# Second-layer-norm grouping and residual adds moved off GpSimd, and a single rotating PSUM schedule for the three FFN matmul stages

A Trainium2 kernel in raw Bass for eight cores, reviewed for correctness before it was run.

## The reference

~~~python
import numpy as np
import jax
import jax.numpy as jnp
def _softmax(x, axis=-1):
    return jax.nn.softmax(x, axis=axis)
def _gelu(x):
    return jax.nn.gelu(x, approximate=True)
def _silu(x):
    return jax.nn.silu(x)
def _sigmoid(x):
    return jax.nn.sigmoid(x)
def _layernorm(x, axis=-1, eps=1e-5):
    m = jnp.mean(x, axis=axis, keepdims=True)
    v = jnp.var(x, axis=axis, keepdims=True)
    return (x - m) / jnp.sqrt(v + eps)
def _scatter_add(tgt, idx, src, axis=0):
    return tgt.at[idx].add(src)
def _segment_sum(src, seg, n):
    return jax.ops.segment_sum(src, seg, n)
kernel_name = 'mk_seq_preln_d1_jaxref_1024_f5beac'
def setup_inputs(seed: int = 0):
    np.random.seed(seed)
    _w = jnp.asarray
    def _L0_attn_setup():
        import jax, jax.numpy as jnp
        import numpy as np
        HEADS = 16
        key = jax.random.key(seed)
        k0, k1, k2, k3 = jax.random.split(key, 4)
        B, S, E, D = (4, 2048, 1024, 64)
        return {'x': jax.random.normal(k0, (B, S, E), dtype=jnp.float32), 'Wq': jax.random.normal(k1, (E, D), dtype=jnp.float32) * E ** (-0.5), 'Wk': jax.random.normal(k2, (E, D), dtype=jnp.float32) * E ** (-0.5), 'Wv': jax.random.normal(k3, (E, D), dtype=jnp.float32) * E ** (-0.5)}
    _L0_attn_in = _L0_attn_setup()
    def _L0_ffn_setup():
        import jax, jax.numpy as jnp
        import numpy as np
        DIM = 1024
        def _reference_tuple_inner(x, W_r, W_k, W_v, mu_r, mu_k):
            B, T, C = x.shape
            x_prev = jnp.concatenate([jnp.zeros((B, 1, C), x.dtype), x[:, :-1, :]], axis=1)
            xr = mu_r * x + (1.0 - mu_r) * x_prev
            xk = mu_k * x + (1.0 - mu_k) * x_prev
            r = jax.nn.sigmoid(jnp.einsum('btc,dc->btd', xr, W_r))
            k = jnp.einsum('btc,dc->btd', xk, W_k)
            k_act = jnp.square(jax.nn.relu(k))
            out = r * jnp.einsum('btc,dc->btd', k_act, W_v)
            new_state = x[:, -1, :]
            return (out, new_state)
        key = jax.random.key(seed)
        ks = jax.random.split(key, 6)
        B, T, C = (8, 2048, DIM)
        x = jax.random.normal(ks[0], (B, T, C), dtype=jnp.float32)
        s = 1.0 / np.sqrt(C)
        W_r = jax.random.uniform(ks[1], (C, C), jnp.float32, -s, s)
        W_k = jax.random.uniform(ks[2], (C, C), jnp.float32, -s, s)
        W_v = jax.random.uniform(ks[3], (C, C), jnp.float32, -s, s)
        mu_r = jax.random.uniform(ks[4], (C,), jnp.float32)
        mu_k = jax.random.uniform(ks[5], (C,), jnp.float32)
        return {'x': x, 'W_r': W_r, 'W_k': W_k, 'W_v': W_v, 'mu_r': mu_r, 'mu_k': mu_k}
    _L0_ffn_in = _L0_ffn_setup()
    _d = {
        "L0_attn_x": _L0_attn_in["x"],
        "L0_attn_Wq": _L0_attn_in["Wq"],
        "L0_attn_Wk": _L0_attn_in["Wk"],
        "L0_attn_Wv": _L0_attn_in["Wv"],
        "L0_ffn_W_r": _L0_ffn_in["W_r"],
        "L0_ffn_W_k": _L0_ffn_in["W_k"],
        "L0_ffn_W_v": _L0_ffn_in["W_v"],
        "L0_ffn_mu_r": _L0_ffn_in["mu_r"],
        "L0_ffn_mu_k": _L0_ffn_in["mu_k"],
    }
    _x0 = _d["L0_attn_x"]
    _d["L0_attn_x"] = jax.random.normal(jax.random.fold_in(jax.random.key(seed), 1), (4, 4096, 1024), dtype=_x0.dtype)
    del _x0
    return _d
def reference(L0_attn_x, L0_attn_Wq, L0_attn_Wk, L0_attn_Wv, L0_ffn_W_r, L0_ffn_W_k, L0_ffn_W_v, L0_ffn_mu_r, L0_ffn_mu_k):
    def _L0_attn_ref(x, Wq, Wk, Wv):
        import jax, jax.numpy as jnp
        import numpy as np
        HEADS = 16
        q = x @ Wq
        k = x @ Wk
        v = x @ Wv
        att = jnp.einsum('bid,bkd->bik', q, k)
        att = jax.nn.softmax(att, axis=1)
        out = jnp.matmul(att, v)
        return jnp.tile(out, (1, 1, HEADS))
    def _L0_ffn_ref(x, W_r, W_k, W_v, mu_r, mu_k):
        import jax, jax.numpy as jnp
        import numpy as np
        DIM = 1024
        def _reference_tuple_inner(x, W_r, W_k, W_v, mu_r, mu_k):
            B, T, C = x.shape
            x_prev = jnp.concatenate([jnp.zeros((B, 1, C), x.dtype), x[:, :-1, :]], axis=1)
            xr = mu_r * x + (1.0 - mu_r) * x_prev
            xk = mu_k * x + (1.0 - mu_k) * x_prev
            r = jax.nn.sigmoid(jnp.einsum('btc,dc->btd', xr, W_r))
            k = jnp.einsum('btc,dc->btd', xk, W_k)
            k_act = jnp.square(jax.nn.relu(k))
            out = r * jnp.einsum('btc,dc->btd', k_act, W_v)
            new_state = x[:, -1, :]
            return (out, new_state)
        return _reference_tuple_inner(x, W_r, W_k, W_v, mu_r, mu_k)[0]
    x = L0_attn_x
    x = x + _L0_attn_ref(_layernorm(x, axis=-1), L0_attn_Wq, L0_attn_Wk, L0_attn_Wv)
    x = x + _L0_ffn_ref(_layernorm(x, axis=-1), L0_ffn_W_r, L0_ffn_W_k, L0_ffn_W_v, L0_ffn_mu_r, L0_ffn_mu_k)
    return x
~~~

## The kernel before

This version passed the check below.

Parts that the change does not touch are left out, as marked.

~~~python
import numpy as np
from contextlib import ExitStack
import concourse.bass as bass
import concourse.mybir as mybir
from concourse.bass_utils import run_bass_kernel_spmd
F32 = mybir.dt.float32
BF16 = mybir.dt.bfloat16
AF = mybir.ActivationFunctionType
ALU = mybir.AluOpType
AX = mybir.AxisListType
S = 4096
C = 1024
D = 64
CT = 8
KT = 32
TT = 32
TOWN = 16
EPS = 1e-5
RC = 1.0 / C
NPT = 16
NA = 8
NF2 = 20
NB = 64
FBLK = [1, 2, 3, 0]
LN2SEQ = [3] + list(range(4, 16)) + [0, 1, 2]
LN2OUT = [3, 4, 5, 6, 7, 0, 1, 2] + list(range(8, 16))
_PROGRAM_CACHE = {}
def unit_order():
    groups = [[], [], [], [], [], [], [], []]
# ... lines 30 to 55 left out
def build_program():
    nc = bass.Bass("TRN2", target_bir_lowering=False)
    x_in = nc.dram_tensor("x_in", [S, C], F32, kind="ExternalInput").ap()
    wqk_in = nc.dram_tensor("wqk_in", [128, 8 * 128], F32, kind="ExternalInput").ap()
    wv_in = nc.dram_tensor("wv_in", [128, 8 * D], F32, kind="ExternalInput").ap()
    wr_in = nc.dram_tensor("wr_in", [128, 8 * C], F32, kind="ExternalInput").ap()
    wk_in = nc.dram_tensor("wk_in", [128, 8 * C], F32, kind="ExternalInput").ap()
    wv2_in = nc.dram_tensor("wv2_in", [128, 8 * C], F32, kind="ExternalInput").ap()
    mu_in = nc.dram_tensor("mu_in", [128, 16], F32, kind="ExternalInput").ap()
    xh_in = nc.dram_tensor("xh_in", [128, 8], F32, kind="ExternalInput").ap()
    hmask_in = nc.dram_tensor("hmask_in", [128, 1], F32, kind="ExternalInput").ap()
    idsw_in = nc.dram_tensor("idsw_in", [128, 256], F32, kind="ExternalInput").ap()
    y_out = nc.dram_tensor("y_out", [2048, C], F32, kind="ExternalOutput").ap()
    groups = unit_order()
    units = [u for g in groups for u in g]
    NU = len(units)
# ... lines 72 to 107 left out
    with ctx:
        idsw = e(nc.sbuf_tensor("idsw", [128, 256], BF16))
        mu = e(nc.sbuf_tensor("mu", [128, 16], F32))
        hmask = e(nc.sbuf_tensor("hmask", [128, 1], F32))
        xh = e(nc.sbuf_tensor("xh", [128, 8], F32))
        onesf = e(nc.sbuf_tensor("onesf", [128, 128], F32))
        mhalf = e(nc.sbuf_tensor("mhalf", [128, 2], F32))
        dumb = e(nc.sbuf_tensor("dumb", [128, 4], F32))
        bnst = e(nc.sbuf_tensor("bnst", [128, 4, 12], F32))
        ag = e(nc.sbuf_tensor("ag", [128, TT, 2], F32))
        nmean = e(nc.sbuf_tensor("nmean", [128, TT], F32))
        vpe = e(nc.sbuf_tensor("vpe", [128, TT], F32))
        rstd = e(nc.sbuf_tensor("rstd", [128, TT], F32))
        so = e(nc.sbuf_tensor("so", [128, TOWN], F32))
        sp = e(nc.sbuf_tensor("sp", [128, TOWN], F32))
        nmean2 = e(nc.sbuf_tensor("nmean2", [128, TOWN], F32))
        vpe2 = e(nc.sbuf_tensor("vpe2", [128, TOWN], F32))
        rstd2 = e(nc.sbuf_tensor("rstd2", [128, TOWN], F32))
        nmr2 = e(nc.sbuf_tensor("nmr2", [128, TOWN], F32))
        negm = e(nc.sbuf_tensor("negm", [128, KT], F32))
        ellp = e(nc.sbuf_tensor("ellp", [128, KT * 8], F32))
        ell = e(nc.sbuf_tensor("ell", [128, KT], F32))
        rell = e(nc.sbuf_tensor("rell", [128, KT], F32))
        hx = e(nc.sbuf_tensor("hx", [128, 16], F32))
        hs = e(nc.sbuf_tensor("hs", [128, 8], F32))
        hz = e(nc.sbuf_tensor("hz", [128, 8], F32))
        junkL = e(nc.sbuf_tensor("junkL", [128, 3, 1024 + KT], BF16))
        vs = e(nc.sbuf_tensor("vs", [128, KT * D], BF16))
# ... lines 136 to 140 left out
        wqk_cm = [nc.sbuf_tensor("wqk", [128, 8, 128], BF16),
                  nc.sbuf_tensor("wv", [128, 8, D], BF16)]
        wqk, wv = opens(wqk_cm)
        closes(wqk_cm)
        xf_cm = [nc.sbuf_tensor("xf", [128, TOWN, D], F32)]
        xf, = [e(cm) for cm in xf_cm]
        p0_cm = [nc.sbuf_tensor("P0", [128, 16, 2048], BF16)]
        P0, = opens(p0_cm)
        closes(p0_cm)
        x1_cm = [nc.sbuf_tensor("x1", [128, TOWN, C], F32)]
        x1, = [e(cm) for cm in x1_cm]
        r1a_cm = [nc.sbuf_tensor("xst", [128, 8, C], F32),
                  nc.sbuf_tensor("zst", [128, 8, C], BF16),
                  nc.sbuf_tensor("zT", [128, 2, 8, 1024], BF16)]
        xst, zst, zT = opens(r1a_cm)
        closes(r1a_cm)
        r1b_cm = [nc.sbuf_tensor("wr", [128, 8, C], BF16),
                  nc.sbuf_tensor("wk", [128, 8, C], BF16),
                  nc.sbuf_tensor("wv2", [128, 8, C], BF16),
                  nc.sbuf_tensor("z1T", [128, 8, 1040], BF16)]
        wr, wk, wv2, z1T = [e(cm) for cm in r1b_cm]
        fold_cm = [nc.sbuf_tensor("fold", [128, 896], F32)]
        fold, = opens(fold_cm)
        closes(fold_cm)
        r1c_cm = [nc.sbuf_tensor("xr", [128, 8, 512], BF16),
                  nc.sbuf_tensor("z1", [128, 2, C], BF16),
                  nc.sbuf_tensor("z1k", [128, C], BF16),
                  nc.sbuf_tensor("fill1", [128, 448], F32)]
        xr, z1, z1k, _f1 = [e(cm) for cm in r1c_cm]
        r2a_cm = [nc.sbuf_tensor("qk1", [128, S], BF16),
                  nc.sbuf_tensor("qk2", [128, S], BF16),
                  nc.sbuf_tensor("Prot", [128, 4, 2048], BF16),
                  nc.sbuf_tensor("junk", [128, 3, 1024], BF16),
                  nc.sbuf_tensor("vT", [128, 2, 512], BF16),
                  nc.sbuf_tensor("v_sb", [128, 4, 2, 4, D], BF16)]
        qk1, qk2, Prot, junk, vT, v_sb = opens(r2a_cm)
        closes(r2a_cm)
        r2b_cm = [nc.sbuf_tensor("dxk", [128, 2, 8, 512], BF16),
                  nc.sbuf_tensor("rr", [128, 4, C], BF16),
                  nc.sbuf_tensor("ka", [128, 8, 512], BF16),
                  nc.sbuf_tensor("tmp", [128, C], F32),
                  nc.sbuf_tensor("out_tok", [128, TOWN, D], F32),
                  nc.sbuf_tensor("rl", [128, 2, 1024], BF16)]
# ... lines 184 to 186 left out
        F = [e(nc.psum_tensor(f"F{i}", [128, 1024], F32)) for i in range(2)]
        tx_cm = [nc.psum_tensor(f"tx{i}", [128, 8, 128], BF16) for i in range(2)]
        tx = opens(tx_cm)
        closes(tx_cm)
        F.append(e(nc.psum_tensor("F2", [128, 1024], F32)))
        tb_cm = [nc.psum_tensor(f"tb{i}", [128, 8, 128], BF16) for i in range(2)]
        tb = opens(tb_cm)
        closes(tb_cm)
        tf_cm = [nc.psum_tensor(f"tf{i}", [128, 512], F32) for i in range(2)]
        tf = opens(tf_cm)
        closes(tf_cm)
        acc = e(nc.psum_tensor("acc", [128, TOWN, D], F32))
        sem = lambda name: e(nc.semaphore(name))
        D_ID = sem("D_ID")
        D_WQK = sem("D_WQK")
        D_WV = sem("D_WV")
        D_C = sem("D_C")
        D_X = [sem(f"D_X{s}") for s in range(8)]
        D_ZT = [sem(f"D_ZT{s}") for s in range(8)]
        D_R = [sem(f"D_R{t}") for t in range(TOWN)]
        D_WR = sem("D_WR")
        D_WK = sem("D_WK")
        D_WV2 = sem("D_WV2")
        D_T2 = [sem(f"D_T2{i}") for i in range(2)]
        D_Y = sem("D_Y")
        V_C = sem("V_C")
        V_ST = sem("V_ST")
        G_ST = sem("G_ST")
        G_Z = sem("G_Z")
        P_T = sem("P_T")
        A_T = sem("A_T")
        V_T = sem("V_T")
        P_QK = sem("P_QK")
        V_QK = sem("V_QK")
        P_SW = sem("P_SW")
        V_SW = sem("V_SW")
        P_V = sem("P_V")
        V_V = sem("V_V")
        P_VT = sem("P_VT")
        V_VT = sem("V_VT")
        P_MX = sem("P_MX")
        V_MX = sem("V_MX")
        P_S = sem("P_S")
        A_EXP = sem("A_EXP")
        V_VS = sem("V_VS")
        P_O = sem("P_O")
        A_TOK = sem("A_TOK")
        G_XF = sem("G_XF")
        V_X1 = sem("V_X1")
        G_X1 = sem("G_X1")
        V_ST2 = sem("V_ST2")
        R_ST2 = sem("R_ST2")
        V_NM = sem("V_NM")
        A_SD = sem("A_SD")
        A_Z1 = sem("A_Z1")
        P_T2 = sem("P_T2")
        V_T2 = sem("V_T2")
        A_T2 = sem("A_T2")
        G_C0 = sem("G_C0")
        V_D = sem("V_D")
        V_XR = sem("V_XR")
        V_XK = sem("V_XK")
        P_R = sem("P_R")
        A_SIG = sem("A_SIG")
        P_K = sem("P_K")
        A_RL = sem("A_RL")
        A_KA = sem("A_KA")
        P_F = sem("P_F")
        V_TMP = sem("V_TMP")
        V_Y = sem("V_Y")
        P_H = sem("P_H")
        V_H = sem("V_H")
        G_H = sem("G_H")
        block = e(nc.Block())
        def own_p(kt):
            return P0[:, kt, :] if kt < 16 else Prot[:, kt % 4, :]
        zt_n = lambda i: 16 * ((i - NPT) // 8 + 1)
        def vkt(kt):
            return v_sb[:, kt // 8, (kt // 4) % 2, kt % 4, :]
        c_blk = lambda q: 16 + 512 * (FBLK[q] % 2)
        xr_n = lambda q, j: 8 + j if q == 0 else 2 * q + 10 + j // 2
        xk_n = lambda q: 8 + q
        LN2GRP = [(3, 8), (8, 16), (0, 3)]
        ln2_grp = lambda t_: 0 if 3 <= t_ < 8 else 1 if t_ >= 8 else 2
        x1_n = lambda q, j: 2 + 4 * q + j
        NP2 = 3
        GX1 = {1: 1, 3: 2, 4: 3}
        vx1_n = lambda s: s + 1 - sum(p < s for p in GX1)
        t2_n = lambda s: 16 * ((s - NP2) // 2 + 1)
        @block.sync
        def _(sy):
# ... lines 278 to 304 left out
            for i in range(24, TT):
                turn_z(i)
            for t_ in range(TOWN):
                sy.wait_ge(P_O, out_pos[t_] + 1)
                sy.dma_start(out=x1[:, t_, :],
                             in_=x_in[t_ * 128:(t_ + 1) * 128, :]).then_inc(D_R[t_], 16)
            for s in range(NP2, 5):
                c0 = 16 + 128 * (LN2SEQ[s] % 8)
                sy.wait_ge(A_Z1, s + 1)
                sy.dma_start_transpose(out=z1T[:, :, c0:c0 + 128],
                                       in_=z1[:, s % 2, :]).then_inc(D_T2[s % 2], 16)
            for q in range(4):
# ... lines 317 to 331 left out
                for j in range(4):
                    t_ = 4 * FBLK[q] + j
                    for h in range(2 if 4 * q + j == 15 else 1):
                        cs = slice(512 * h, 512 * h + 512) if 4 * q + j == 15 else slice(0, C)
                        sy.wait_ge(V_Y, 4 * q + j + 1 + h)
                        sy.dma_start(out=y_out[t_ * 128:(t_ + 1) * 128, cs],
                                     in_=x1[:, t_, cs]).then_inc(D_Y, 16)
            sy.wait_ge(D_Y, 16 * (TOWN + 1))
        @block.gpsimd
        def _(g):
# ... lines 342 to 346 left out
            def scale(a, w, n):
# ... lines 348 to 350 left out
                g.tensor_scalar(vpe[:, a:a + w], ag[:, a:a + w, 1], EPS, None,
                                ALU.add).then_inc(G_ST, 1)
                g.wait_ge(G_ST, 3 * n + 2)
                g.tensor_tensor(rstd[:, a:a + w], vpe[:, a:a + w],
# ... lines 355 to 357 left out
            def apply(i):
                if NPT <= i - 8:
                    g.wait_ge(D_ZT[i % 8], zt_n(i - 8))
                elif i >= 8:
                    g.wait_ge(P_T, i - 7)
                g.tensor_scalar(zst[:, i % 8, :], xst[:, i % 8, :],
                                nmean[:, i:i + 1], rstd[:, i:i + 1],
                                ALU.add, ALU.mult).then_inc(G_Z, 1)
            for h in range(TT // 2):
                scale(2 * h, 2, h)
# ... lines 368 to 375 left out
            g.dma_start(out=wr[:, :, :].rearrange("p a b -> p (a b)"),
                        in_=wr_in).then_inc(D_WR, 16)
            for t_ in range(TOWN):
                g.wait_ge(D_R[t_], 16)
                n = 4 * t_
                g.tensor_tensor(fold[:, 0:512], x1[:, t_, 0:512], x1[:, t_, 512:1024],
                                ALU.add).then_inc(G_XF, 1)
                g.wait_ge(G_XF, n + 1)
                g.tensor_tensor(fold[:, 512:768], fold[:, 0:256], fold[:, 256:512],
                                ALU.add).then_inc(G_XF, 1)
                g.wait_ge(G_XF, n + 2)
                g.tensor_tensor(fold[:, 768:896], fold[:, 512:640], fold[:, 640:768],
                                ALU.add).then_inc(G_XF, 1)
                g.wait_ge(G_XF, n + 3)
                g.tensor_tensor(xf[:, t_, :], fold[:, 768:832], fold[:, 832:896],
                                ALU.add).then_inc(G_XF, 1)
                if t_ == 4:
                    g.dma_start(out=wk[:, :, :].rearrange("p a b -> p (a b)"),
                                in_=wk_in).then_inc(D_WK, 16)
                if t_ == 8:
                    g.dma_start(out=wv2[:, :, :].rearrange("p a b -> p (a b)"),
                                in_=wv2_in).then_inc(D_WV2, 16)
            g.wait_ge(A_TOK, 1)
            for s in GX1:
                t_ = LN2SEQ[s]
                g.wait_ge(G_XF, 4 * t_ + 4)
                g.tensor_tensor(
                    x1[:, t_, :], x1[:, t_, :],
                    bass.AP(out_tok, t_ * D, [[TOWN * D, 128], [0, 16], [1, D]]),
                    ALU.add).then_inc(G_X1, 1)
            for i in (1, 2):
                a, b = LN2GRP[i]
                g.wait_ge(V_ST2, 7 * i + 6)
                g.wait_ge(R_ST2, i)
                g.tensor_tensor(rstd2[:, a:b], vpe2[:, a:b],
                                bass.AP(mhalf, 0, [[2, 128], [0, b - a]]),
                                ALU.pow).then_inc(R_ST2, 1)
            g.wait_ge(D_T2[0], t2_n(4))
            g.wait_ge(V_XK, xk_n(0))
            g.tensor_copy(z1T[:, :, 15:16], z1T[:, :, 1039:1040]).then_inc(G_C0, 1)
            g.wait_ge(V_H, 7)
            g.tensor_tensor(hs[:, 4:5], hs[:, 3:4], mhalf[:, 0:1], ALU.pow).then_inc(G_H, 1)
        @block.vector
        def _(v):
# ... lines 420 to 432 left out
            def t_evac(i):
                v.wait_ge(P_T, i + 1)
                v.tensor_copy(zT[:, i // 8, :, (i % 8) * 128:(i % 8 + 1) * 128],
                              tx[i % 2][:, :, :]).then_inc(V_T, 1)
            def qk_evac(n):
                v.wait_ge(P_QK, n + 1)
# ... lines 439 to 525 left out
            for kt in range(KT):
# ... lines 527 to 532 left out
                v.tensor_scalar(vs[:, kt * D:(kt + 1) * D], vkt(kt),
                                rell[:, kt:kt + 1], None, ALU.mult).then_inc(V_VS, 1)
            def ln2_x1(s):
                t_ = LN2SEQ[s]
                v.wait_ge(D_R[t_], 16)
                v.wait_ge(G_XF, 4 * t_ + 4)
                v.tensor_tensor(
                    x1[:, t_, :], x1[:, t_, :],
                    bass.AP(out_tok, t_ * D, [[TOWN * D, 128], [0, 16], [1, D]]),
                    ALU.add).then_inc(V_X1, 1)
            def ln2_stats(i):
                a, b = LN2GRP[i]
# ... lines 545 to 551 left out
                v.scalar_tensor_tensor(w, xf[:, a:b, :], 0.125, o,
                                       ALU.mult, ALU.add).then_inc(V_ST2, 1)
                v.wait_ge(V_ST2, n + 1)
                v.scalar_tensor_tensor(od, bass.AP(so, a, [[TOWN, 128], [1, b - a], [0, D]]),
                                       -1.0 / D, o, ALU.mult, ALU.add).then_inc(V_ST2, 1)
                v.wait_ge(V_ST2, n + 3)
                v.tensor_tensor(w, w, od, ALU.mult).then_inc(V_ST2, 1)
                v.wait_ge(V_ST2, n + 4)
                v.reduce_sum(sp[:, a:b], w, axis=AX.X).then_inc(V_ST2, 1)
                v.wait_ge(V_ST2, n + 5)
                v.scalar_tensor_tensor(vpe2[:, a:b], sp[:, a:b], 1.0 / D, vpe[:, a:b],
                                       ALU.mult, ALU.add).then_inc(V_ST2, 1)
                v.scalar_tensor_tensor(nmean2[:, a:b], so[:, a:b], -1.0 / D, ag[:, a:b, 0],
                                       ALU.mult, ALU.subtract).then_inc(V_ST2, 1)
            def ln2_shift(i):
                a, b = LN2GRP[i]
                if i == 0:
                    v.wait_ge(A_SD, 1)
                    v.reciprocal(rstd2[:, a:b], vpe2[:, a:b]).then_inc(R_ST2, 1)
                v.wait_ge(V_ST2, 7 * i + 7)
                v.wait_ge(R_ST2, i + 1)
                v.tensor_tensor(nmr2[:, a:b], nmean2[:, a:b], rstd2[:, a:b],
                                ALU.mult).then_inc(V_NM, 1)
            def mix_d(c0, w, o, q, n_d):
                v.tensor_tensor(dxk[:, q % 2, :, o:o + w], z1T[:, :, c0:c0 + w],
                                z1T[:, :, c0 - 1:c0 + w - 1], ALU.subtract).then_inc(V_D, 1)
                v.wait_ge(V_D, n_d)
            def mix_r(c0, w, o, q):
                for ct in range(CT):
                    ins = v.scalar_tensor_tensor(
                        xr[:, ct, o:o + w], dxk[:, q % 2, ct, o:o + w], mu[:, ct:ct + 1],
                        z1T[:, ct, c0 - 1:c0 + w - 1], ALU.mult, ALU.add)
                    if ct == CT - 1 or q == 0 and o == 0:
                        ins.then_inc(V_XR, 1)
            def mix_k(q):
                c0 = c_blk(q)
                v.wait_ge(V_XR, xr_n(q, 3))
                for ct in range(CT):
                    ins = v.scalar_tensor_tensor(
                        dxk[:, q % 2, ct, :], dxk[:, q % 2, ct, :], mu[:, 8 + ct:9 + ct],
                        z1T[:, ct, c0 - 1:c0 + 511], ALU.mult, ALU.add)
                    if ct == CT - 1 or q == 0:
                        ins.then_inc(V_XK, 1)
            v.wait_ge(A_TOK, 1)
            v.wait_ge(G_XF, 4 * 8)
            ln2_stats(0)
            ln2_shift(0)
            v.wait_ge(P_H, 2)
            v.tensor_copy(hs[:, 7:8], F[0][:, 0:1]).then_inc(V_H, 1)
            ln2_x1(0)
            ln2_x1(2)
            v.wait_ge(P_T2, 1)
            v.tensor_copy(z1T[:, :, c_blk(0):c_blk(0) + 128], tx[1][:, :, :]).then_inc(V_T2, 1)
            v.wait_ge(P_T2, 2)
            v.tensor_copy(z1T[:, :, c_blk(0) - 1:c_blk(0)],
                          tx[0][:, :, 127:128]).then_inc(V_T2, 1)
            v.wait_ge(D_C, 48)
            v.wait_ge(V_T2, 2)
            mix_d(c_blk(0), 128, 0, 0, 1)
            mix_r(c_blk(0), 128, 0, 0)
            v.wait_ge(A_T2, 1)
            mix_d(c_blk(0) + 128, 128, 128, 0, 2)
            mix_r(c_blk(0) + 128, 128, 128, 0)
            v.wait_ge(D_T2[1], t2_n(3))
            mix_d(c_blk(0) + 256, 128, 256, 0, 3)
            mix_r(c_blk(0) + 256, 128, 256, 0)
            v.wait_ge(D_T2[0], t2_n(4))
            mix_d(c_blk(0) + 384, 128, 384, 0, 4)
            mix_r(c_blk(0) + 384, 128, 384, 0)
            for q in range(4):
                mix_k(q)
                if q == 1:
# ... lines 624 to 635 left out
                    v.scalar_tensor_tensor(hs[:, 3:4], hs[:, 6:7], EPS, hs[:, 2:3],
                                           ALU.add, ALU.subtract).then_inc(V_H, 1)
                if q == 0:
                    v.wait_ge(V_H, 1)
                    v.tensor_scalar(hx[:, 0:8], xh[:, :], hs[:, 7:8], None,
                                    ALU.add).then_inc(V_H, 1)
                    v.wait_ge(V_H, 2)
                    v.tensor_tensor(hx[:, 8:16], hx[:, 0:8], hx[:, 0:8],
                                    ALU.mult).then_inc(V_H, 1)
                    v.wait_ge(A_TOK, 3)
                    v.wait_ge(G_XF, 4 * TOWN)
                    ln2_stats(1)
                    ln2_x1(5)
                    ln2_shift(1)
                    ln2_x1(6)
                    ln2_x1(7)
                    ln2_x1(8)
                    ln2_stats(2)
                    ln2_shift(2)
                if q == 1:
                    for s in range(9, 13):
                        ln2_x1(s)
                if q == 2:
                    for s in range(13, 16):
                        ln2_x1(s)
                    v.wait_ge(G_H, 1)
                    v.tensor_scalar(hz[:, :], hx[:, 0:8], hs[:, 5:6], hs[:, 4:5],
                                    ALU.subtract, ALU.mult).then_inc(V_H, 1)
                    v.wait_ge(V_H, 8)
                    v.tensor_scalar(z1T[:, :, 15], hz[:, :], hmask[:, 0:1], None,
                                    ALU.mult).then_inc(V_H, 1)
                    v.wait_ge(V_H, 9)
                if q < 3:
# ... lines 669 to 672 left out
                    for h in range(2):
                        c0 = c_blk(q + 1) + 256 * h
                        for s in (x1_n(q + 1, 2 * h) - 1, x1_n(q + 1, 2 * h + 1) - 1):
                            v.wait_ge(D_T2[s % 2], t2_n(s))
# ... lines 677 to 679 left out
                for j in range(4):
                    t_ = 4 * FBLK[q] + j
                    v.wait_ge(P_F, 4 * q + j + 1)
                    v.wait_ge(A_SIG, 4 * q + j + 1)
                    if q or j:
                        v.wait_ge(V_Y, 4 * q + j)
                    if 4 * q + j < 15:
                        v.tensor_tensor(tmp[:, :], F[(8 + j) % 3][:, :], rr[:, j, :],
                                        ALU.mult).then_inc(V_TMP, 1)
                        v.wait_ge(V_TMP, 4 * q + j + 1)
                        v.tensor_tensor(x1[:, t_, :], x1[:, t_, :], tmp[:, :],
                                        ALU.add).then_inc(V_Y, 1)
                    else:
                        for h in range(2):
                            cs = slice(512 * h, 512 * h + 512)
                            v.wait_ge(P_F, 16 + h)
                            v.tensor_tensor(tmp[:, cs], F[(8 + j) % 3][:, cs], rr[:, j, cs],
                                            ALU.mult).then_inc(V_TMP, 1)
                            v.wait_ge(V_TMP, 16 + h)
                            v.tensor_tensor(x1[:, t_, cs], x1[:, t_, cs], tmp[:, cs],
                                            ALU.add).then_inc(V_Y, 1)
        @block.tensor
        def _(t):
            ident = idsw[:, 0:128]
            swap = idsw[:, 128:256]
            def T(i):
                t.wait_ge(G_Z, i + 1)
                if i - 2 >= NA:
                    t.wait_ge(V_T, i - 1 - NA)
                elif i >= 2:
                    t.wait_ge(A_T, i - 1)
                for ct in range(CT):
                    ins = t.transpose(tx[i % 2][:, ct, :],
                                      zst[:, i % 8, ct * 128:(ct + 1) * 128], ident)
                ins.then_inc(P_T, 1)
            def QK(n):
                if n == 0:
                    t.wait_ge(D_WQK, 16)
                if n < 2:
                    t.wait_ge(A_T, 4 * n + 4)
                elif n < 4:
                    t.wait_ge(V_T, 4 * n + 4 - NA)
                else:
                    for i in range(4 * n, 4 * n + 4):
                        t.wait_ge(D_ZT[i % 8], zt_n(i))
                if n >= 1:
                    t.wait_ge(V_MX, n)
                for ct in range(CT):
                    ins = t.matmul(tf[0][:, :], wqk[:, ct, :],
                                   zT[:, (n // 2) % 2, ct, (n % 2) * 512:(n % 2 + 1) * 512],
                                   start=(ct == 0), stop=(ct == CT - 1),
                                   skip_group_check=True)
                ins.then_inc(P_QK, 1)
            def SW(n):
                t.wait_ge(V_QK, n + 1)
# ... lines 735 to 740 left out
            def MX(n):
# ... lines 742 to 746 left out
                for a in range(4):
                    kt = 4 * n + a
                    ins = t.matmul(tf[0][:, a * 128:(a + 1) * 128],
                                   kk[h, kt * 128:(kt + 1) * 128], qq[h, 0:512:4],
                                   start=True, stop=True, skip_group_check=True,
                                   tile_position=(64 if n else 0, 0))
                ins.then_inc(P_MX, 1)
            def VP(sc):
                if sc == 0:
                    t.wait_ge(D_WV, 16)
                t.wait_ge(V_SW, 2 * sc + 2)
                for ct in range(CT):
                    for h in range(2):
# ... lines 760 to 763 left out
                        if ct == CT - 1:
                            ins.then_inc(P_V, 1)
            def VT(sc):
                t.wait_ge(V_V, sc + 1)
                for m in range(4):
                    ins = t.transpose(tb[1][:, m, :],
                                      vT[:, sc % 2, m * 128:(m + 1) * 128], ident)
                ins.then_inc(P_VT, 1)
            def fill(u_):
                kt, i0, w = units[u_]
# ... lines 774 to 787 left out
            def out_mm(kt):
                t.wait_ge(V_VS, 3 * kt + 3)
                for i, t_ in enumerate(LN2OUT):
# ... lines 791 to 794 left out
                    if i == 15 or kt == KT - 1 and i == 7:
                        ins.then_inc(P_O, 1)
            begun = 0
            def scores(n):
# ... lines 799 to 887 left out
            for kt in range(KT):
                for h in range(2):
                    ins = t.matmul(F[0][64 * h:64 * h + 64, 0:1],
                                   vs[:, kt * D:(kt + 1) * D],
                                   junkL[:, halo_unit[kt] % 3, 1054 - kt:1055 - kt],
# ... lines 893 to 895 left out
                    if kt == KT - 1:
                        ins.then_inc(P_H, 1)
            def T2(s, n, to):
                t.wait_ge(A_Z1, n)
                for ct in range(CT):
                    src = (z1k[:, ct * 128:(ct + 1) * 128] if s == 0
                           else z1[:, s % 2, ct * 128:(ct + 1) * 128])
                    ins = t.transpose(to[:, ct, :], src, ident)
                ins.then_inc(P_T2, 1)
            def R(q, j):
                if q == 0 and j == 0:
                    t.wait_ge(D_WR, 16)
                    t.wait_ge(V_H, 1)
                else:
                    t.wait_ge(V_XR, xr_n(q, j))
                if j < 3 and q >= 1:
                    t.wait_ge(V_TMP, 4 * (q - 1) + j + 2)
                if j == 3:
                    t.wait_ge(A_RL, 4 * q + 2)
                f = F[j % 3] if j < 3 else F[1]
                for ct in range(CT):
                    if q == 0 and j == 0:
                        t.wait_ge(V_XR, ct + 1)
                    for hh in range(2):
                        ins = t.matmul(f[:, hh * 512:(hh + 1) * 512],
                                       xr[:, ct, j * 128:(j + 1) * 128],
                                       wr[:, ct, hh * 512:(hh + 1) * 512],
                                       start=(ct == 0), stop=(ct == CT - 1),
                                       skip_group_check=True)
                ins.then_inc(P_R, 1)
            def K(q, k_):
                if q == 0 and k_ == 0:
                    t.wait_ge(D_WK, 16)
                else:
                    t.wait_ge(V_XK, xk_n(q) if q else 8)
                if k_ < 3:
                    t.wait_ge(A_SIG, 4 * q + k_ + 1)
                else:
                    t.wait_ge(A_RL, 4 * q + 1)
                for dd in range(2):
                    dt = 2 * k_ + dd
                    for ct in range(CT):
                        if q == 0 and k_ == 0 and dd == 0:
                            t.wait_ge(V_XK, ct + 1)
                        ins = t.matmul(F[k_ % 3][:, dd * 512:(dd + 1) * 512],
                                       wk[:, ct, dt * 128:(dt + 1) * 128],
                                       dxk[:, q % 2, ct, :],
                                       start=(ct == 0), stop=(ct == CT - 1),
                                       skip_group_check=True)
                ins.then_inc(P_K, 1)
            def V(q, j):
                if j == 0:
                    t.wait_ge(A_RL, 4 * q + 3)
                    t.wait_ge(A_KA, 4 * q + 4)
                    if q == 0:
                        t.wait_ge(D_WV2, 16)
                if j == 1:
                    t.wait_ge(A_RL, 4 * q + 4)
                if j == 2:
                    t.wait_ge(A_SIG, 4 * q + 4)
                if j == 3:
                    t.wait_ge(V_TMP, 4 * q + 1)
                last = 4 * q + j == 15
                for i in range(16):
                    dt, hh = (i % 8, i // 8) if last else (i // 2, i % 2)
                    ins = t.matmul(F[(8 + j) % 3][:, hh * 512:(hh + 1) * 512],
                                   ka[:, dt, j * 128:(j + 1) * 128],
                                   wv2[:, dt, hh * 512:(hh + 1) * 512],
                                   start=(dt == 0), stop=(dt == CT - 1),
                                   skip_group_check=True)
                    if i == 15 or last and i == 7:
                        ins.then_inc(P_F, 1)
            T2(1, 1, tx[1])
            T2(0, 2, tx[0])
            t.wait_ge(A_TOK, 3)
            T2(2, 3, tb[0])
            R(0, 0)
            R(0, 1)
            R(0, 2)
            for q in range(4):
                if q >= 1:
                    R(q, 0)
                    R(q, 1)
                    R(q, 2)
                for k_ in range(4):
                    K(q, k_)
                R(q, 3)
                V(q, 0)
                V(q, 1)
                V(q, 2)
                V(q, 3)
                if q == 0:
                    t.wait_ge(V_C, 2)
                    t.wait_ge(V_H, 3)
                    t.matmul(tf[1][:, 0:16], onesf[:, :], hx[:, :], start=True, stop=True,
                             skip_group_check=True).then_inc(P_H, 1)
        @block.scalar
        def _(sc):
            sc.wait_ge(V_C, 3)
            sc.activation(dumb[:, 1:2], dumb[:, 0:1], AF.Exp)
            def t_evac(i):
                sc.wait_ge(P_T, i + 1)
                sc.activation(zT[:, i // 8, :, (i % 8) * 128:(i % 8 + 1) * 128],
                              tx[i % 2][:, :, :], AF.Copy).then_inc(A_T, 1)
            def exps(u_):
                kt, i0, w = units[u_]
                if u_ in g_first:
                    sc.wait_ge(V_MX, g_first[u_] + 1)
                if i0 == 0 and kt >= 20:
                    sc.wait_ge(P_O, out_pos[kt - 4] + 1)
                if i0 < 2048:
                    dst = own_p(kt)[:, i0:i0 + w]
                elif i0 == 2048:
                    dst = junk[:, u_ % 3, :]
                else:
                    dst = junkL[:, u_ % 3, 31 - kt:31 - kt + 1024]
                sc.wait_ge(P_S, ps_after[u_])
# ... lines 1013 to 1017 left out
            for u_ in range(NU):
                exps(u_)
            sc.activation(dumb[:, 2:3], dumb[:, 0:1], AF.Sqrt)
            sc.wait_ge(P_O, KT)
            sc.activation(out_tok[:, 3:8, :], acc[:, 3:8, :], AF.Copy).then_inc(A_TOK, 1)
            sc.activation(out_tok[:, 0:3, :], acc[:, 0:3, :], AF.Copy).then_inc(A_TOK, 1)
            sc.wait_ge(P_O, KT + 1)
            sc.activation(out_tok[:, 8:16, :], acc[:, 8:16, :], AF.Copy).then_inc(A_TOK, 1)
            def ln2_apply(s):
                t_ = LN2SEQ[s]
                if s in GX1:
                    sc.wait_ge(G_X1, GX1[s])
                else:
                    sc.wait_ge(V_X1, vx1_n(s))
                sc.wait_ge(V_NM, ln2_grp(t_) + 1)
                if s == 3:
                    sc.wait_ge(P_T2, 1)
                elif s == 4:
                    sc.wait_ge(P_T2, 3)
                elif s > 4:
                    sc.wait_ge(D_T2[s % 2], t2_n(s - 2))
                sc.activation(z1k[:, :] if s == 0 else z1[:, s % 2, :], x1[:, t_, :],
                              AF.Identity,
                              bias=nmr2[:, t_:t_ + 1],
                              scale=rstd2[:, t_:t_ + 1]).then_inc(A_Z1, 1)
            def sig(q, j):
                sc.wait_ge(P_R, 4 * q + j + 1)
                if q >= 1:
                    sc.wait_ge(V_TMP, 4 * (q - 1) + j + 1)
                f = F[j % 3] if j < 3 else F[1]
                sc.activation(rr[:, j, :], f[:, :], AF.Sigmoid).then_inc(A_SIG, 1)
            def relu_sq(q, k_):
                sc.wait_ge(P_K, 4 * q + k_ + 1)
                sc.activation(rl[:, k_ % 2, :], F[k_ % 3][:, :], AF.Relu).then_inc(A_RL, 1)
                if q >= 1 and k_ == 0:
                    sc.wait_ge(P_F, 4 * q)
                sc.wait_ge(A_RL, 4 * q + k_ + 1)
                sc.activation(ka[:, 2 * k_:2 * k_ + 2, :].rearrange("p a b -> p (a b)"),
                              rl[:, k_ % 2, :], AF.Square).then_inc(A_KA, 1)
            sc.wait_ge(V_ST2, 6)
            sc.activation(vpe2[:, 3:8], vpe2[:, 3:8], AF.Sqrt).then_inc(A_SD, 1)
            ln2_apply(1)
            ln2_apply(0)
            ln2_apply(2)
            ln2_apply(3)
            sc.wait_ge(P_T2, 3)
            sc.activation(z1T[:, :, c_blk(0) + 128:c_blk(0) + 256], tb[0][:, :, :],
                          AF.Copy).then_inc(A_T2, 1)
            ln2_apply(4)
            sig(0, 0)
            sig(0, 1)
            sig(0, 2)
            for q in range(4):
                if q >= 1:
                    sig(q, 0)
                    sig(q, 1)
                    sig(q, 2)
                nx = [x1_n(q + 1, j) - 1 for j in range(4)] if q < 3 else []
                if nx:
                    ln2_apply(nx[0])
# ... lines 1078 to 1083 left out
                relu_sq(q, 2)
                if nx and nx[3] < 16:
                    ln2_apply(nx[3])
                relu_sq(q, 3)
                sig(q, 3)
    return nc
def kernel(L0_attn_x, L0_attn_Wq, L0_attn_Wk, L0_attn_Wv,
           L0_ffn_W_r, L0_ffn_W_k, L0_ffn_W_v, L0_ffn_mu_r, L0_ffn_mu_k):
# ... lines 1092 to 1135 left out
~~~

## The change

The change puts every second-layer residual add on the Vector engine, widens the first layer-norm group to tiles 3 to 9, and moves one transpose evacuation to the Scalar engine. In the FFN it replaces the hand-assigned PSUM buffers with one list, `FSEQ`, that deals R, K and V units over `F[0..2]` in issue order and derives each reuse wait from the unit three places earlier. R of the next block is issued ahead of V of the current block, so that TensorE has work while Scalar and Vector drain.

~~~diff
--- before.py
+++ after.py
@@ -22,9 +22,9 @@
 NF2 = 20
 NB = 64
 FBLK = [1, 2, 3, 0]
 LN2SEQ = [3] + list(range(4, 16)) + [0, 1, 2]
-LN2OUT = [3, 4, 5, 6, 7, 0, 1, 2] + list(range(8, 16))
+LN2OUT = list(range(16))
 _PROGRAM_CACHE = {}
 def unit_order():
     groups = [[], [], [], [], [], [], [], []]
     for kt in range(4):
@@ -232,9 +232,8 @@
         P_O = sem("P_O")
         A_TOK = sem("A_TOK")
         G_XF = sem("G_XF")
         V_X1 = sem("V_X1")
-        G_X1 = sem("G_X1")
         V_ST2 = sem("V_ST2")
         R_ST2 = sem("R_ST2")
         V_NM = sem("V_NM")
         A_SD = sem("A_SD")
@@ -265,14 +264,22 @@
             return v_sb[:, kt // 8, (kt // 4) % 2, kt % 4, :]
         c_blk = lambda q: 16 + 512 * (FBLK[q] % 2)
         xr_n = lambda q, j: 8 + j if q == 0 else 2 * q + 10 + j // 2
         xk_n = lambda q: 8 + q
-        LN2GRP = [(3, 8), (8, 16), (0, 3)]
-        ln2_grp = lambda t_: 0 if 3 <= t_ < 8 else 1 if t_ >= 8 else 2
+        LN2GRP = [(3, 10), (10, 16), (0, 3)]
+        ln2_grp = lambda t_: 0 if 3 <= t_ < 10 else 1 if t_ >= 10 else 2
         x1_n = lambda q, j: 2 + 4 * q + j
         NP2 = 3
-        GX1 = {1: 1, 3: 2, 4: 3}
-        vx1_n = lambda s: s + 1 - sum(p < s for p in GX1)
+        X1SEQ = [1, 0, 2, 3, 4]
+        vx1_n = lambda s: (X1SEQ.index(s) if s < 5 else s) + 1
+        FSEQ = []
+        for q in range(4):
+            FSEQ += [("R", q, j) for j in range(1 if q else 0, 4 if q < 3 else 3)]
+            FSEQ += [("K", q, k_) for k_ in range(4)]
+            FSEQ += [("R", q + 1, 0) if q < 3 else ("R", 3, 3)]
+            FSEQ += [("V", q, j) for j in range(4)]
+        f_at = {p: i for i, p in enumerate(FSEQ)}
+        f_unit = lambda *p: F[f_at[p] % 3]
         t2_n = lambda s: 16 * ((s - NP2) // 2 + 1)
         @block.sync
         def _(sy):
             def load_x(i):
@@ -394,16 +401,8 @@
                                 in_=wk_in).then_inc(D_WK, 16)
                 if t_ == 8:
                     g.dma_start(out=wv2[:, :, :].rearrange("p a b -> p (a b)"),
                                 in_=wv2_in).then_inc(D_WV2, 16)
-            g.wait_ge(A_TOK, 1)
-            for s in GX1:
-                t_ = LN2SEQ[s]
-                g.wait_ge(G_XF, 4 * t_ + 4)
-                g.tensor_tensor(
-                    x1[:, t_, :], x1[:, t_, :],
-                    bass.AP(out_tok, t_ * D, [[TOWN * D, 128], [0, 16], [1, D]]),
-                    ALU.add).then_inc(G_X1, 1)
             for i in (1, 2):
                 a, b = LN2GRP[i]
                 g.wait_ge(V_ST2, 7 * i + 6)
                 g.wait_ge(R_ST2, i)
@@ -591,26 +590,28 @@
                         dxk[:, q % 2, ct, :], dxk[:, q % 2, ct, :], mu[:, 8 + ct:9 + ct],
                         z1T[:, ct, c0 - 1:c0 + 511], ALU.mult, ALU.add)
                     if ct == CT - 1 or q == 0:
                         ins.then_inc(V_XK, 1)
-            v.wait_ge(A_TOK, 1)
-            v.wait_ge(G_XF, 4 * 8)
+            v.wait_ge(A_TOK, 2)
+            v.wait_ge(G_XF, 4 * TOWN)
             ln2_stats(0)
+            ln2_x1(X1SEQ[0])
             ln2_shift(0)
+            ln2_x1(X1SEQ[1])
             v.wait_ge(P_H, 2)
             v.tensor_copy(hs[:, 7:8], F[0][:, 0:1]).then_inc(V_H, 1)
-            ln2_x1(0)
-            ln2_x1(2)
-            v.wait_ge(P_T2, 1)
-            v.tensor_copy(z1T[:, :, c_blk(0):c_blk(0) + 128], tx[1][:, :, :]).then_inc(V_T2, 1)
+            ln2_x1(X1SEQ[2])
+            ln2_x1(X1SEQ[3])
             v.wait_ge(P_T2, 2)
             v.tensor_copy(z1T[:, :, c_blk(0) - 1:c_blk(0)],
                           tx[0][:, :, 127:128]).then_inc(V_T2, 1)
             v.wait_ge(D_C, 48)
-            v.wait_ge(V_T2, 2)
+            v.wait_ge(A_T2, 1)
+            v.wait_ge(V_T2, 1)
             mix_d(c_blk(0), 128, 0, 0, 1)
             mix_r(c_blk(0), 128, 0, 0)
-            v.wait_ge(A_T2, 1)
+            ln2_x1(X1SEQ[4])
+            v.wait_ge(A_T2, 2)
             mix_d(c_blk(0) + 128, 128, 128, 0, 2)
             mix_r(c_blk(0) + 128, 128, 128, 0)
             v.wait_ge(D_T2[1], t2_n(3))
             mix_d(c_blk(0) + 256, 128, 256, 0, 3)
@@ -641,15 +642,14 @@
                                     ALU.add).then_inc(V_H, 1)
                     v.wait_ge(V_H, 2)
                     v.tensor_tensor(hx[:, 8:16], hx[:, 0:8], hx[:, 0:8],
                                     ALU.mult).then_inc(V_H, 1)
+                    ln2_x1(5)
+                    ln2_x1(6)
                     v.wait_ge(A_TOK, 3)
-                    v.wait_ge(G_XF, 4 * TOWN)
                     ln2_stats(1)
-                    ln2_x1(5)
+                    ln2_x1(7)
                     ln2_shift(1)
-                    ln2_x1(6)
-                    ln2_x1(7)
                     ln2_x1(8)
                     ln2_stats(2)
                     ln2_shift(2)
                 if q == 1:
@@ -683,18 +683,18 @@
                     v.wait_ge(A_SIG, 4 * q + j + 1)
                     if q or j:
                         v.wait_ge(V_Y, 4 * q + j)
                     if 4 * q + j < 15:
-                        v.tensor_tensor(tmp[:, :], F[(8 + j) % 3][:, :], rr[:, j, :],
+                        v.tensor_tensor(tmp[:, :], f_unit("V", q, j)[:, :], rr[:, j, :],
                                         ALU.mult).then_inc(V_TMP, 1)
                         v.wait_ge(V_TMP, 4 * q + j + 1)
                         v.tensor_tensor(x1[:, t_, :], x1[:, t_, :], tmp[:, :],
                                         ALU.add).then_inc(V_Y, 1)
                     else:
                         for h in range(2):
                             cs = slice(512 * h, 512 * h + 512)
                             v.wait_ge(P_F, 16 + h)
-                            v.tensor_tensor(tmp[:, cs], F[(8 + j) % 3][:, cs], rr[:, j, cs],
+                            v.tensor_tensor(tmp[:, cs], f_unit("V", q, j)[:, cs], rr[:, j, cs],
                                             ALU.mult).then_inc(V_TMP, 1)
                             v.wait_ge(V_TMP, 16 + h)
                             v.tensor_tensor(x1[:, t_, cs], x1[:, t_, cs], tmp[:, cs],
                                             ALU.add).then_inc(V_Y, 1)
@@ -901,19 +901,25 @@
                     src = (z1k[:, ct * 128:(ct + 1) * 128] if s == 0
                            else z1[:, s % 2, ct * 128:(ct + 1) * 128])
                     ins = t.transpose(to[:, ct, :], src, ident)
                 ins.then_inc(P_T2, 1)
+            def f_free(*p):
+                if f_at[p] >= 3:
+                    kind, q, i = FSEQ[f_at[p] - 3]
+                    if kind == "R":
+                        t.wait_ge(A_SIG, 4 * q + i + 1)
+                    elif kind == "K":
+                        t.wait_ge(A_RL, 4 * q + i + 1)
+                    else:
+                        t.wait_ge(V_TMP, 4 * q + i + 1)
             def R(q, j):
                 if q == 0 and j == 0:
                     t.wait_ge(D_WR, 16)
                     t.wait_ge(V_H, 1)
                 else:
                     t.wait_ge(V_XR, xr_n(q, j))
-                if j < 3 and q >= 1:
-                    t.wait_ge(V_TMP, 4 * (q - 1) + j + 2)
-                if j == 3:
-                    t.wait_ge(A_RL, 4 * q + 2)
-                f = F[j % 3] if j < 3 else F[1]
+                f_free("R", q, j)
+                f = f_unit("R", q, j)
                 for ct in range(CT):
                     if q == 0 and j == 0:
                         t.wait_ge(V_XR, ct + 1)
                     for hh in range(2):
@@ -927,39 +933,32 @@
                 if q == 0 and k_ == 0:
                     t.wait_ge(D_WK, 16)
                 else:
                     t.wait_ge(V_XK, xk_n(q) if q else 8)
-                if k_ < 3:
-                    t.wait_ge(A_SIG, 4 * q + k_ + 1)
-                else:
-                    t.wait_ge(A_RL, 4 * q + 1)
+                f_free("K", q, k_)
+                f = f_unit("K", q, k_)
                 for dd in range(2):
                     dt = 2 * k_ + dd
                     for ct in range(CT):
                         if q == 0 and k_ == 0 and dd == 0:
                             t.wait_ge(V_XK, ct + 1)
-                        ins = t.matmul(F[k_ % 3][:, dd * 512:(dd + 1) * 512],
+                        ins = t.matmul(f[:, dd * 512:(dd + 1) * 512],
                                        wk[:, ct, dt * 128:(dt + 1) * 128],
                                        dxk[:, q % 2, ct, :],
                                        start=(ct == 0), stop=(ct == CT - 1),
                                        skip_group_check=True)
                 ins.then_inc(P_K, 1)
             def V(q, j):
                 if j == 0:
-                    t.wait_ge(A_RL, 4 * q + 3)
                     t.wait_ge(A_KA, 4 * q + 4)
                     if q == 0:
                         t.wait_ge(D_WV2, 16)
-                if j == 1:
-                    t.wait_ge(A_RL, 4 * q + 4)
-                if j == 2:
-                    t.wait_ge(A_SIG, 4 * q + 4)
-                if j == 3:
-                    t.wait_ge(V_TMP, 4 * q + 1)
+                f_free("V", q, j)
+                f = f_unit("V", q, j)
                 last = 4 * q + j == 15
                 for i in range(16):
                     dt, hh = (i % 8, i // 8) if last else (i // 2, i % 2)
-                    ins = t.matmul(F[(8 + j) % 3][:, hh * 512:(hh + 1) * 512],
+                    ins = t.matmul(f[:, hh * 512:(hh + 1) * 512],
                                    ka[:, dt, j * 128:(j + 1) * 128],
                                    wv2[:, dt, hh * 512:(hh + 1) * 512],
                                    start=(dt == 0), stop=(dt == CT - 1),
                                    skip_group_check=True)
@@ -968,28 +967,29 @@
             T2(1, 1, tx[1])
             T2(0, 2, tx[0])
             t.wait_ge(A_TOK, 3)
             T2(2, 3, tb[0])
-            R(0, 0)
-            R(0, 1)
-            R(0, 2)
+            for j in range(4):
+                R(0, j)
             for q in range(4):
-                if q >= 1:
-                    R(q, 0)
-                    R(q, 1)
-                    R(q, 2)
                 for k_ in range(4):
                     K(q, k_)
-                R(q, 3)
-                V(q, 0)
-                V(q, 1)
-                V(q, 2)
-                V(q, 3)
+                if q < 3:
+                    R(q + 1, 0)
+                else:
+                    R(3, 3)
+                for j in range(4):
+                    V(q, j)
                 if q == 0:
                     t.wait_ge(V_C, 2)
                     t.wait_ge(V_H, 3)
                     t.matmul(tf[1][:, 0:16], onesf[:, :], hx[:, :], start=True, stop=True,
                              skip_group_check=True).then_inc(P_H, 1)
+                if q < 3:
+                    R(q + 1, 1)
+                    R(q + 1, 2)
+                if q < 2:
+                    R(q + 1, 3)
         @block.scalar
         def _(sc):
             sc.wait_ge(V_C, 3)
             sc.activation(dumb[:, 1:2], dumb[:, 0:1], AF.Exp)
@@ -1019,17 +1019,14 @@
                 exps(u_)
             sc.activation(dumb[:, 2:3], dumb[:, 0:1], AF.Sqrt)
             sc.wait_ge(P_O, KT)
             sc.activation(out_tok[:, 3:8, :], acc[:, 3:8, :], AF.Copy).then_inc(A_TOK, 1)
-            sc.activation(out_tok[:, 0:3, :], acc[:, 0:3, :], AF.Copy).then_inc(A_TOK, 1)
             sc.wait_ge(P_O, KT + 1)
             sc.activation(out_tok[:, 8:16, :], acc[:, 8:16, :], AF.Copy).then_inc(A_TOK, 1)
+            sc.activation(out_tok[:, 0:3, :], acc[:, 0:3, :], AF.Copy).then_inc(A_TOK, 1)
             def ln2_apply(s):
                 t_ = LN2SEQ[s]
-                if s in GX1:
-                    sc.wait_ge(G_X1, GX1[s])
-                else:
-                    sc.wait_ge(V_X1, vx1_n(s))
+                sc.wait_ge(V_X1, vx1_n(s))
                 sc.wait_ge(V_NM, ln2_grp(t_) + 1)
                 if s == 3:
                     sc.wait_ge(P_T2, 1)
                 elif s == 4:
@@ -1043,36 +1040,33 @@
             def sig(q, j):
                 sc.wait_ge(P_R, 4 * q + j + 1)
                 if q >= 1:
                     sc.wait_ge(V_TMP, 4 * (q - 1) + j + 1)
-                f = F[j % 3] if j < 3 else F[1]
-                sc.activation(rr[:, j, :], f[:, :], AF.Sigmoid).then_inc(A_SIG, 1)
+                sc.activation(rr[:, j, :], f_unit("R", q, j)[:, :], AF.Sigmoid).then_inc(A_SIG, 1)
             def relu_sq(q, k_):
                 sc.wait_ge(P_K, 4 * q + k_ + 1)
-                sc.activation(rl[:, k_ % 2, :], F[k_ % 3][:, :], AF.Relu).then_inc(A_RL, 1)
+                sc.activation(rl[:, k_ % 2, :], f_unit("K", q, k_)[:, :], AF.Relu).then_inc(A_RL, 1)
                 if q >= 1 and k_ == 0:
                     sc.wait_ge(P_F, 4 * q)
                 sc.wait_ge(A_RL, 4 * q + k_ + 1)
                 sc.activation(ka[:, 2 * k_:2 * k_ + 2, :].rearrange("p a b -> p (a b)"),
                               rl[:, k_ % 2, :], AF.Square).then_inc(A_KA, 1)
             sc.wait_ge(V_ST2, 6)
-            sc.activation(vpe2[:, 3:8], vpe2[:, 3:8], AF.Sqrt).then_inc(A_SD, 1)
+            sc.activation(vpe2[:, 3:10], vpe2[:, 3:10], AF.Sqrt).then_inc(A_SD, 1)
             ln2_apply(1)
             ln2_apply(0)
+            sc.wait_ge(P_T2, 1)
+            sc.activation(z1T[:, :, c_blk(0):c_blk(0) + 128], tx[1][:, :, :],
+                          AF.Copy).then_inc(A_T2, 1)
             ln2_apply(2)
             ln2_apply(3)
             sc.wait_ge(P_T2, 3)
             sc.activation(z1T[:, :, c_blk(0) + 128:c_blk(0) + 256], tb[0][:, :, :],
                           AF.Copy).then_inc(A_T2, 1)
             ln2_apply(4)
-            sig(0, 0)
-            sig(0, 1)
-            sig(0, 2)
+            for j in range(4):
+                sig(0, j)
             for q in range(4):
-                if q >= 1:
-                    sig(q, 0)
-                    sig(q, 1)
-                    sig(q, 2)
                 nx = [x1_n(q + 1, j) - 1 for j in range(4)] if q < 3 else []
                 if nx:
                     ln2_apply(nx[0])
                 relu_sq(q, 0)
@@ -1084,9 +1078,15 @@
                 relu_sq(q, 2)
                 if nx and nx[3] < 16:
                     ln2_apply(nx[3])
                 relu_sq(q, 3)
-                sig(q, 3)
+                if q < 3:
+                    sig(q + 1, 0)
+                    sig(q + 1, 1)
+                    sig(q + 1, 2)
+                if q < 2:
+                    sig(q + 1, 3)
+            sig(3, 3)
     return nc
 def kernel(L0_attn_x, L0_attn_Wq, L0_attn_Wk, L0_attn_Wv,
            L0_ffn_W_r, L0_ffn_W_k, L0_ffn_W_v, L0_ffn_mu_r, L0_ffn_mu_k):
     x = np.ascontiguousarray(np.asarray(L0_attn_x, dtype=np.float32))
~~~

## The check

The check is the build for the chip, then a run in the instruction-level simulator with its race detector on. The run must end, and the outputs must be finite and agree with the reference within bounds. The ways it can end:

A. it passes
B. a data race: two accesses to the same memory (SBUF, PSUM or DRAM) that nothing orders, a PSUM bank conflict among them
C. a semaphore race: a wait that different increments can meet, or an increment or clear that is not ordered with a wait and can change what the wait sees
D. deadlock or hang: instructions wait on each other for ever, whether the build finds the cycle, the simulator stops, or the run times out
E. NaN or inf turns up in an output or on the way
F. wrong values: finite, but they differ from the reference by more than the check allows
G. a read of memory that was never written or still holds another tile's data, or an access out of bounds
H. the build refuses the kernel: no space, an operand or instruction that the hardware rules do not allow, or a check of the builder such as low-precision accumulation
I. the chip stops the program with an error

## The review, before the run

**FFN PSUM rotation (highest risk).** `FSEQ` must equal TensorE issue order.
- The list gives 13 entries for q=0 (R00..R03, K×4, R10, V×4), then 12, 12 and 11, so indices run 0 to 47.
- The tensor block issues R(0,0..3). Per q it then issues K×4, R(q+1,0) or R(3,3), V×4, R(q+1,1), R(q+1,2), and R(q+1,3) if q<2. The two orders match.
- `f_free` waits on the reader of entry n-3: A_SIG for R, A_RL for K, V_TMP for V. Samples:
  - R(0,3) on F0 waits A_SIG≥1.
  - K(0,3) on F1 waits A_RL≥1.
  - V(0,2) on F2 waits A_SIG≥5, for R(1,0).
  - K(3,0) on F0 waits V_TMP≥12.
  - V(3,3) on F2 waits V_TMP≥13.
- Readers use the same `f_unit`. P_R and A_SIG still count 4q+j+1, because R and sig both stay in (q,j) order.

**First use of each F buffer.** Entries 0 to 2 have no `f_free` wait.
- F0 holds the halo sum, and R(0,0) keeps `t.wait_ge(V_H, 1)`.
- F2 aliases `tx[0]` and `tx[1]`. R(0,2) needs V_XR≥10, which Vector reaches only after `v.wait_ge(A_T2, 1)` and its own `tx[0]` copy, so both reads are ordered.

**Deadlock around R(q+1,0) ahead of V(q).**
- R(1,0) needs V_XR≥12. Vector mixes block q+1 before draining V(q). That mix needs applies 5 to 8, which Scalar runs before `relu_sq(0,3)`.
- V(0,2) needs sig(1,0), which needs P_R≥5 and V_TMP≥1. V_TMP≥1 needs only V(0,0), so there is no cycle.
- sig(1,1..3) need R(1,1..3), which wait on V_TMP 2 to 4; these come from V(0,1..3).
- At the tail, R(3,3) waits A_RL≥14, V(3,0) waits A_KA≥16, and sig(3,3) follows `relu_sq(3,3)`. V(3,2) waits A_SIG≥16. This closes.

**rr and xr reuse.**
- sig(q,j) still waits V_TMP≥4(q-1)+j+1.
- The Vector wait that protects `xr` lies in omitted lines. R(q,3) now comes earlier for q<3, so any P_R-based wait stays satisfiable.

**acc and out_tok.**
- `acc` aliases `tf`/`tb`: tiles 0–7 lie in one bank and 8–15 in the other. The first eight outputs are still tiles 0–7, so P_O=32 covers the 3:8 copy while TensorE writes the other bank.
- The 0:3 copy is now A_TOK 3, and T2(2) into `tb[0]` waits for exactly that.
- Stats(0) reads tiles 3–9 after A_TOK≥2. Residual adds 5 and 6 (tiles 8 and 9) need only A_TOK 2. Tiles 0–2 are read after A_TOK 3.

**Layer-norm counts.**
- V_X1 order on Vector is 1,0,2,3,4, then 5 onwards. `vx1_n` gives 2,1,3,4,5,6…, which agrees.
- `ln2_grp` puts s=0..6 in group 0, s=7..12 in group 1 and the rest in group 2. The sqrt slice `3:10` matches the group.
- V_ST2 remains 7 per group. R_ST2 goes 1 on Vector, then 2 and 3 on GpSimd.

**Start-up chain.**
- Scalar's order is apply 1, apply 0, copy of `tx[1]` (A_T2=1), apply 2, apply 3, copy of `tb[0]` (A_T2=2), apply 4.
- Vector issues adds 1,0,2,3 before waiting P_T2≥2 and A_T2≥1. Add 4 comes before the A_T2≥2 wait, which does not need apply 4.
- V_T2 now has one increment and the wait is 1.
- Scalar writes z1T columns 528–655 and Vector writes 527, so they are disjoint.

**fold over xr.** `fold` aliases the head of `xr`. The removed GpSimd add used to give this order transitively; `v.wait_ge(G_XF, 4 * TOWN)` now gives it directly before any `mix_r`.

**Numerics and shapes.** The formulas are the same, though `rstd2` of tiles 8 and 9 now comes from Scalar's square root and Vector's reciprocal instead of GpSimd's `pow`. Group widths are 7, 6 and 3, none above the earlier maximum of 8, so the stats scratch should fit.

**Least trusted.** The `start` condition in `out_mm` is not shown. `LN2OUT` now begins with tile 0 instead of 3. If the bank-clearing matmul were picked by tile number 3 rather than by position `i`, tiles 0–2 would lose their first partial sum. The loop enumerates `i`, so position is far likelier. The omitted Vector waits before the next block's mix come second.

Chances: A 87, B 4, C 1, D 3, E 1, F 2, G 1, H 1, I 0.
Forecast: A.

## The result

The version passed the check. It also gave the right result on a Trainium2 chip.

## Which parts matter

Each of these was run through the same check:

- the change without its part at lines 1047 to 1088 (from `f = F[j % 3] if j < 3 else F[1]`) of the kernel before: read memory that it had not written, or went out of bounds ("RuntimeError: Attempt to read data for sbuf tensor z1T (id: 44) accessed memory that's potentially conflicting with /   - zT (line 137, ")

## Why

**Rotation of F[0..2].** `FSEQ` has 13 + 12 + 12 + 11 = 48 entries, and the tensor block issues its units in that order. Each unit n uses F[n % 3], and `f_free` waits on the reader of unit n-3.
- V(0,2) is entry 11 in F2. Entry 8 is R(1,0), so it waits A_SIG≥5.
- K(3,0) is entry 39 in F0. Entry 36 is V(2,3), so it waits V_TMP≥12.
- R(3,3) is entry 43 in F1. Entry 40 is K(3,1), so it waits A_RL≥14.

Readers take the buffer from the same `f_unit`. The buffer and the wait both come from this list, so each wait names its buffer's previous reader as long as TensorE issues the units in list order.

**R(q+1,0) ahead of V(q).** On TensorE, R(1,0) stands before V(0,0). R(1,0) waits for V_XR≥12. Vector makes that mix before it drains V(0), so R(1,0) does not need V(0). `sig(1,0)` needs V_TMP≥1, which needs V(0,0) but not V(0,2). V(0,2) is the unit that waits for `sig(1,0)`, so no cycle closes.

**First use of each F buffer.** Entries 0 to 2 have no `f_free` wait. R(0,0) keeps `t.wait_ge(V_H, 1)` for the halo column in F0. R(0,1) and R(0,2) wait V_XR≥9 and ≥10. Vector reaches those counts after `v.wait_ge(A_T2, 2)`, which Scalar raises after all its `exps`. F2 lies over `tx[0]` and `tx[1]`, and both have been read by then.

**First mixing input.** Scalar now copies `tx[1]` into z1T columns 528 to 655 as its first A_T2 increment. Vector writes column 527, then waits `v.wait_ge(A_T2, 1)` and `v.wait_ge(V_T2, 1)` before `mix_d(c_blk(0), 128, 0, 0, 1)`.

The run without lines 1047 to 1088 bears on this place. It restores the old Scalar code while Vector no longer copies `tx[1]`. The only remaining A_T2 increment is the `tb[0]` copy into columns 656 to 783. It satisfies the wait for 1, and nobody writes 528 to 655 before the first mix.

z1T starts 48 KiB into its region, after `wr`, `wk` and `wv2`. zT also starts at 48 KiB, after `xst` and `zst`. The reported read of z1T "potentially conflicting with" zT fits this. The message names no instruction, so `mix_d` as the reader is inferred from the code.

**Groups and copies.** Group 0 is now tiles 3 to 9, so it needs `out_tok` from the 3:8 and 8:16 copies. Those are A_TOK 1 and 2 in the new order, and Vector waits `v.wait_ge(A_TOK, 2)`. Tiles 0 to 2 come with A_TOK 3, which also guards T2(2) into `tb[0]` over `acc`. A wait left at 1 would have let the statistics run before the copy of tiles 8 and 9 (not run). A square root left at `3:8` would have given those two tiles 1/(variance + EPS) as scale (not run by itself: the left-out run also restored `3:8`, but its failure does not show it).

**Residual counts.** Vector does the adds in the order 1, 0, 2, 3, 4, 5 and up, and `vx1_n` returns 2, 1, 3, 4, 5, 6 and up for s = 0 onward.

**fold over xr.** `v.wait_ge(G_XF, 4 * TOWN)` puts every use of `fold` before the first `mix_r`.

**Not settled.** Only one left-out part was run. It also reverted the `sig` and `relu_sq` buffers, the order of the `sig` calls and the square-root slice, which that failure does not test. The `start` flag in `out_mm` and Vector's waits before the next mix are left out above. The pass covers them; the printed code does not.

## On a chip

The version also gave the right result on a Trainium2 chip, so the simulator pass is not the only evidence. The Trainium skill's page "PSUM — Partial Sum Buffer" says that two engines on one bank and quadrant at once raise an error and mostly corrupt colliding reads. The code keeps `tx[0]` and `tx[1]` in separate 2 KiB banks and orders reuse by semaphores, but nothing shown says how many chip runs were made.

## The review in hindsight

The forecast of A was right. Two steps decided it: matching all 48 `FSEQ` entries against TensorE's issue order with sample waits, and following the start-up chain in "Scalar's order is apply 1, apply 0, copy of `tx[1]` (A_T2=1)". The second traces the hand-over whose Scalar half is missing in the left-out run.

One gap is real. Under "First use of each F buffer" the review closes F0 and F2 but says nothing of F1, although entry 1 has no `f_free` wait either. The code closes it: R(0,1) needs V_XR≥9, which follows `v.wait_ge(A_T2, 2)`, and that increment comes after Scalar's last `exps`.

A smaller one: it notes that columns 528 to 655 and 527 are disjoint, but not that z1T lies over zT. That overlap is why losing the copy shows up as a read of another tensor's memory.

## What to carry to other kernels

When a copy moves from one engine to another, renumber both semaphores and check which increment meets each wait. In the run with the Scalar part left out, the remaining copy could satisfy a wait meant for the missing one, and the tool reported a read of z1T that potentially conflicts with zT. Where tensors share memory, list for each column range its writer and the wait that puts the reader after it.
